# A change to a kernel

A Trainium2 kernel in raw Bass. Each change is traced through the code before it is run; then its result is given, and at the end why.

## The inputs

The reference program's inputs, by name, type and shape:

~~~text
L0_attn_x: float32 [2, 1024, 128]
L0_attn_Wq: float32 [128, 128]
L0_attn_bq: float32 [128]
L0_attn_Wk: float32 [128, 128]
L0_attn_bk: float32 [128]
L0_attn_Wv: float32 [128, 128]
L0_attn_bv: float32 [128]
L0_attn_Wp: float32 [128, 128]
L0_attn_bp: float32 [128]
L0_attn_rel_bias_table: float32 [32, 16]
L0_ffn_Wr: float32 [128, 8]
L0_ffn_norm_w: float32 [8, 128]
L0_ffn_Wg: float32 [8, 128, 256]
L0_ffn_Wu: float32 [8, 128, 256]
L0_ffn_Wd: float32 [8, 256, 128]
L0_ffn_f_norm: float32 [128]
L0_ffn_fWg: float32 [128, 64]
L0_ffn_fWu: float32 [128, 64]
L0_ffn_fWd: float32 [64, 128]
~~~

## The kernel

This version passes the check below. Parts that the changes do not touch are left out, as marked.

~~~python
from contextlib import ExitStack
import concourse.bass as bass
from concourse import mybir
F32 = mybir.dt.float32
BF16 = mybir.dt.bfloat16
U32 = mybir.dt.uint32
I32 = mybir.dt.int32
ALU = mybir.AluOpType
ACT = mybir.ActivationFunctionType
AX = mybir.AxisListType
P = 128
B, T, C = 2, 1024, 128
H, D = 16, 8
TPB = T // P
TT = B * TPB
HG = 4
NG = B * H // HG
CH = 4
NCH = TT // CH
CW = CH * P
NB = 32
NV = 3 * P
QK_ROWS = 9 * D
M_ROW = QK_ROWS
VW = 32
E_NUM, FF, F4, CAP = 8, 256, 64, 512
STACK_IN = 6 * 16
WARM_FIRST, WARM_STACK, WARM_SLOTS = 8, 8, 32
NBUF = 3
PBUF = 4
ROW = C + 4
SCALE = float(D) ** -0.5
LN_EPS, RMS_EPS = 1e-5, 1e-6
FAR = 1.0e6
BIG = 3.0e38
UNITS = [(0, 0), (0, 1), (0, 2), (0, 3), (1, 0), (1, 4), (1, 1), (1, 5), (1, 2), (1, 6), (1, 3), (1, 7)]
NU = len(UNITS)
SUNITS = [(0, (0, 1, 2, 3))] + [(t, hs) for t in (1, 2, 3) for hs in ((0, 1), (2, 3))] \
    + [(t, (g,)) for t in (4, 5, 6, 7) for g in range(HG)]
AV_LAG = 3
AV_AT = [0, 3, 1, 0, 4, 4, 3, 2, 3, 4, 3, 2]
Y_AT = (10, 4)
S_AT = [0, 0, 2, 3, 5, 7, 12, 13, 18, 21, 24, 25, 28, 30, 32, 34, 38, 40, 41, 44, 46, 48, 50]
M_AT = 58
def first_col(qb, kt):
    return max(0, kt - CH * qb) * P
def near(qb, kt):
    lo, hi = max(kt, CH * qb), min(kt + 2, CH * qb + CH)
    return (lo - CH * qb) * P, (hi - CH * qb) * P, (lo - kt) * P
NEAR = [n for n, u in enumerate(UNITS) if near(*u)[0] < near(*u)[1]]
NN = len(NEAR)
def s_offset(t, k):
    return k * (t + 1) * P if t < 2 else k * 512
SPANS = [(0, TPB), (TPB, TT)]
SPAN_ENDS = {end // CH - 1: i for i, (_, end) in enumerate(SPANS)}
SPAN_STARTS = {first: i for i, (first, _) in enumerate(SPANS)}
TOKENS_AT = {0: [("A", 0), ("A", 1)], 1: [("B", 0), ("B", 1)], 5: [("C", 0), ("C", 1)], 6: [("D", 0)],
             9: [("A", 2), ("X", 0), ("E", 0)], 10: [("NEAR", 10)], 11: [("NEAR", 11), ("B", 2)]}
LAST_NEAR = [10, 11]
N_FLIP = H * 2 * P // 512
TOKENS_LAST = [("A", 3), ("B", 3), ("F", 0), ("F", 1), ("C", 2), ("C", 3), ("D", 1), ("X", 1), ("E", 1),
               ("F", 2), ("F", 3), ("G", 0), ("G", 1), ("G", 2), ("G", 3)]
def exp_plan(last):
    out = []
    for u in range(NU):
        back = -1 if u < AV_LAG else 0
        tile = (u - AV_LAG) % NU
        items = [("ST", u, g) for g in range(HG)]
        av = [("AV", tile, back)]
        if tile == NU - 1 or tile == CH - 1:
            av.append(("EVAC", 1 if tile == NU - 1 else 0, back))
        items[AV_AT[u]:AV_AT[u]] = av
        if u == Y_AT[1]:
            items.append(("Y", 1, -1))
        if u == Y_AT[0] - 2 * last:
            items.append(("Y", 0, 0))
        out += items
    return out
def plan(prev, do_s, do_t, last):
    out = []
    for n, item in enumerate(exp_plan(last) + [None]):
        if do_s:
            out += [("S", su) for su in range(len(SUNITS)) if S_AT[su] == n]
            if n == M_AT:
                out.append(("M",))
        if n % 6 == 5 and n // 6 < N_FLIP and not do_t:
            out.append(("FLIP", n // 6))
        if item and do_t and (prev or item[0] == "ST" or item[-1] == 0):
            out.append(item)
        if last and item and item[0] == "ST" and item[2] == HG - 1:
            out += TOKENS_AT.get(item[1], [])
    if last:
        out += [("AV", t, 0) for t in range(NU - AV_LAG, NU)] + [("EVAC", 1, 0), ("Y", 1, 0)]
    return out
def positive(v):
    return not isinstance(v, int) or v > 0
def layer_kernel(nc, x, Wq, bq, Wk, bk, Wv, bv, Wp, bp, table, Wr, norm_w, Wg, Wu, Wd, f_norm,
                 fWg, fWu, fWd, c_wide, c_onehot, c_mask, c_rows, c_ones, out):
    ctx = ExitStack()
    with ctx:
        def sb(name, shape, dt=F32):
            return ctx.enter_context(nc.sbuf_tensor(name, shape, dt))
        def sem(name):
            return ctx.enter_context(nc.semaphore(name))
        q_parts = nc.dram_tensor("q_parts", [NG, 3, D, HG * T], BF16, kind="Internal")
        k_parts = nc.dram_tensor("k_parts", [NG, 3, D, HG * T], BF16, kind="Internal")
        g_vec = nc.dram_tensor("g_vec", [H, NV], F32, kind="Internal")
        r_vec = nc.dram_tensor("r_vec", [H, NV], BF16, kind="Internal")
        slots = nc.dram_tensor("slots", [E_NUM * CAP, ROW], F32, kind="Internal")
        ps_slot = ctx.enter_context(nc.psum_tensor("ps_slot", [P, 2, 1024], F32))
        ps_st = ctx.enter_context(nc.psum_tensor("ps_st", [P, 3, 512], F32))
        ps_av = ctx.enter_context(nc.psum_tensor("ps_av", [P, 512], F32))
        wide = sb("wide", [P, 2 * T + 5 * P + E_NUM + TT])
        cos_t, sin_t = wide[:, 0:T], wide[:, T:2 * T]
        ident = wide[:, 2 * T:2 * T + P]
        below = wide[:, 2 * T + P:2 * T + 2 * P]
        swap = wide[:, 2 * T + 2 * P:2 * T + 4 * P]
        flip = wide[:, 2 * T + 4 * P:2 * T + 5 * P]
        expert_no = wide[:, 2 * T + 5 * P:2 * T + 5 * P + E_NUM]
        token_no = wide[:, 2 * T + 5 * P + E_NUM:2 * T + 5 * P + E_NUM + TT]
        onehot = sb("onehot", [NB, 2 * NV])
        vmask = sb("vmask", [H, 2, NV])
        tab = sb("tab", [NB, H])
        ident_b = sb("ident_b", [P, P], BF16)
        flip_b = sb("flip_b", [P, P], BF16)
        below_b = sb("below_b", [P, P], BF16)
        ones_b = sb("ones_b", [P, P], BF16)
        x_sb = sb("x_sb", [P, TT, C])
        w_attn = sb("w_attn", [P, 8, C])
        bcol = sb("bcol", [P, 2])
        bcol_perm = sb("bcol_perm", [P, 4])
        bv_row = sb("bv_row", [P, C])
        bp_row = sb("bp_row", [P, C])
        stats = sb("stats", [P, TT, 6])
        mv = sb("mv", [P, TT, 2])
        rstd = sb("rstd", [P, 2, TT])
        newton = sb("newton", [P, 4, TT])
        q_stack = sb("q_stack", [P, NBUF, HG, T], BF16)
        k_stack = sb("k_stack", [P, NBUF, HG, T], BF16)
        v_all = sb("v_all", [P, NG, TPB * HG * D])
        v_grp = sb("v_grp", [P, NBUF, TPB, HG, VW])
        f_all = sb("f_all", [P, H * 2 * P])
        b_all = sb("b_all", [P, H * 2 * P], BF16)
        f_grp = sb("f_grp", [P, NBUF, HG, 2 * P])
        b_grp = sb("b_grp", [P, NBUF, HG, 2 * P], BF16)
        probs = sb("probs", [P, PBUF, HG, 512])
        neg_max = sb("neg_max", [P, HG, TPB])
        max_rest = sb("max_rest", [P, HG * TPB])
        max_parts = sb("max_parts", [P, 3, HG * TPB], BF16)
        max_rows = sb("max_rows", [3 * HG * TPB, P], BF16)
        y_raw = sb("y_raw", [P, 2, 512])
        y_rcp = sb("y_rcp", [P, 2, CH, HG])
# ... lines 153 to 171 left out
        def stack_floats(st, buf, n):
            return st[:, buf, :, :].rearrange("p g t -> p (g t)").bitcast(F32).rearrange("p (e f) -> p e f", e=n)
        wg_all, wu_all = stack_floats(q_stack, 2, E_NUM), stack_floats(k_stack, 2, E_NUM)
        wd_all = stack_floats(k_stack, 0, 2 * E_NUM)
        def col(i, n=1):
            return small[:, i * TT:(i + n) * TT].rearrange("p (t k) -> p t k", k=n)
# ... lines 178 to 290 left out
        def step_args(i):
            return [(2 + 3 * i + j, (2 + j) % NBUF, i + (2 + j) // NBUF) for j in range(3)]
        def slot_base(s):
            if isinstance(s, int) and s < 2:
                return 24 * s
            return 26 * s - 3
        def base_parity(s):
            return slot_base(s) % 2 if isinstance(s, int) else 1
        def flip_bank(j):
            return ps_st[:, j % 4, :] if j % 4 < 3 else ps_av[:, :]
        def load_tiles(eng, dst, vec):
            src = bass.AP(tensor=vec, offset=0, ap=[[1, P], [NV, H], [1, 2 * P]])
            eng.dma_start(dst[:, :].rearrange("p (h c) -> p h c", h=H), src).then_inc(toep_in, 16)
        def load_group(eng, dst, src, n, buf, sems):
            w = HG * 2 * P
            eng.dma_start(dst[:, buf, :, :].rearrange("p g c -> p (g c)"),
                          src[:, bass.ds((n % (H // HG)) * w, w)]).then_inc(sems[buf], 16)
        @block.sync
        def _(sp):
            for c in range(NCH):
                sp.dma_start(x_sb[:, c * CH:(c + 1) * CH, :], x_tiles[:, c * CH:(c + 1) * CH, :]).then_inc(x_in[c], 16)
                if c == 1:
                    for i, w in enumerate((Wq, Wk, Wv, Wp)):
                        sp.dma_start(w_attn[:, i, :], w[:, :]).then_inc(w_in, 16)
            def store_parts(c):
                for i, dst in enumerate((q_parts, k_parts)):
                    sp.wait_ge(part_lo, 2 * c + i + 1)
                    for a in range(3):
                        n0, tok = (c // 2) * 4, (c % 2) * CW
                        ap = bass.AP(tensor=dst, offset=(n0 * 3 + a) * HG * D * T + tok,
                                     ap=[[3 * HG * D * T, 4], [T, HG * D], [1, CW]])
                        sp.dma_start(ap, part_f[i][c % 2][:, a, :]).then_inc(parts_out[i][c % 2], 16)
# ... lines 323 to 340 left out
            def load_stack(n, buf):
                for a in range(3):
                    sp.dma_start(q_stack[24 * a:24 * a + 24, buf, :, :].rearrange("p g t -> p (g t)"),
                                 bass.AP(tensor=q_parts, offset=n * (3 * HG * D * T) + a * (HG * D * T),
                                         ap=[[0, 3], [HG * T, D], [1, HG * T]])).then_inc(stack_in[buf], 16)
                sp.dma_start(k_stack[0:QK_ROWS, buf, :, :].rearrange("p g t -> p (g t)"),
                             bass.AP(tensor=k_parts, offset=n * (3 * HG * D * T),
                                     ap=[[0, 3], [HG * T, 3 * D], [1, HG * T]])).then_inc(stack_in[buf], 16)
                sp.dma_start(q_stack[M_ROW:M_ROW + 3, buf, :, :].rearrange("p g t -> p (g t)").bitcast(F32),
                             c_ones[3:6, 0:HG * T // 2]).then_inc(stack_in[buf], 16)
                load_group(sp, b_grp, b_all, n, buf, stack_in)
# ... lines 352 to 365 left out
            def step(s, buf, fill, more=True):
                if more:
                    if positive(48 * (s - 1)):
                        sp.wait_ge(near_done, NN * (s - 1))
                        sp.sem_inc(stack_free, 1)
                    load_stack((s + 1) % NG, (buf + 1) % NBUF)
                    load_group(sp, f_grp, f_all, s + 1, (buf + 1) % NBUF, factors_in)
                sp.wait_ge(mrows_sb, s + 1)
                sp.dma_start(q_stack[M_ROW:M_ROW + 3, buf, :, :].rearrange("a g (t p) -> a (g t) p", p=P),
                             max_rows[:, :]).then_inc(mrows_in, 16)
# ... lines 376 to 384 left out
            def load_slots(e, i):
                src = slots[bass.ds(e * CAP, CAP), :].rearrange("(p j) c -> p j c", j=4)
                sp.dma_start(slot_in[i], src).then_inc(es_in[i], 16)
# ... lines 388 to 392 left out
            def more_slots(e, i):
                sp.wait_ge(ewt_done, 2 * (e - 1))
                sp.sem_inc(slots_free, 1)
                load_slots(e, i)
# ... lines 397 to 400 left out
        def _(pool):
# ... lines 402 to 431 left out
            def step(s, buf, fill, last=False):
                fbuf = (buf - 1) % NBUF
                pool.wait_ge(factors_in[fbuf], 16 * (fill + 1))
                for r, u in enumerate(NEAR):
                    if last and u in LAST_NEAR:
                        continue
                    qb, kt = UNITS[u]
                    lo, hi, fo = near(qb, kt)
                    pr = probs[:, u % PBUF, :, lo:hi]
                    pool.wait_ge(exp_done, 48 * (s - 1) + HG * (u + 1))
                    if fo == 0:
                        diag = probs[:, u % PBUF, :, lo:lo + P]
                        pool.sem_inc(tile_seen, 1)
                        pool.affine_select(out=diag, in_=diag, compare_op=ALU.is_ge, fill=0.0, base=0,
                                           pattern=[[0, HG], [1, P]], channel_multiplier=-1).then_inc(masked, 1)
                        pool.wait_ge(masked, TPB * (s - 1) + kt + 1)
                    pool.tensor_tensor(pr, pr, f_grp[:, fbuf, :, fo:fo + hi - lo], ALU.mult).then_inc(near_done, 1)
            step(1, 1, 0)
            with pool.Fori(0, 2) as i:
                for j, (s, buf, _) in enumerate(step_args(i)):
                    step(s, buf, i + (1 + j) // NBUF)
            step(NG, NG % NBUF, (NG - 1) // NBUF, last=True)
# ... lines 454 to 463 left out
            def add_rows(e, i):
                pool.wait_ge(eo_done, 5 * (e + 1))
                if positive(e):
                    pool.wait_ge(added, 64 * e)
                    pool.sem_inc(add_turn, 1)
                for j in range(4):
                    pool.indirect_dma_start(out[:, :], bass.IndirectOffsetOnAxis(ap=e_tok[:, i, j:j + 1], axis=0),
                                            e_out[i][:, j, :], None, bounds_check=B * T + CAP - 1,
                                            oob_is_err=True, compute_op=ALU.add).then_inc(added, 16)
# ... lines 473 to 479 left out
        def _(act):
# ... lines 481 to 488 left out
            def copy_xnT(c):
                act.wait_ge(xnT_ps, c + 1)
                if c >= 2:
                    act.wait_ge(v_ps, c - 1)
                act.activation(xnT[c % 2], ps_av[:, :], ACT.Copy).then_inc(xnT_sb, 1)
# ... lines 494 to 507 left out
            def copy_v(n, buf):
                act.activation(v_grp[:, buf, :, :, 0:D],
                               v_all[:, bass.ds(n, 1), :].rearrange("p a (t g d) -> p (a t) g d", g=HG, d=D),
                               ACT.Copy).then_inc(v_copied, 1)
            def token_exp(b):
                act.wait_ge(ex_ready, b + 1)
                part = col(16, 9)[:, SPANS[b][0]:SPANS[b][1], :]
                act.activation(part, part, ACT.Exp).then_inc(ex_done, 1)
            def step(s, buf, fill, prev=True, do_s=True, last=False):
                for what in plan(prev, do_s, True, last):
                    if what[0] == "X":
                        token_exp(what[1])
                    if what[0] == "M":
                        copy_v(s, buf)
                    if what[0] == "ST":
                        u, g = what[1:]
                        qb, kt = UNITS[u]
                        c0 = first_col(qb, kt)
                        if g == 0 and (u >= PBUF or positive(NU * (s - 1))):
                            act.wait_ge(av_done, NU * (s - 1) + u - PBUF + 1)
                        n = HG * u + g
                        act.wait_ge(scores, 48 * (s - 1) + n + 1)
                        act.activation(probs[:, u % PBUF, g, c0:512], ps_st[:, n % 3, c0:512], ACT.Exp,
                                       scale=SCALE).then_inc(exp_done, 1)
                    if what[0] == "EVAC":
                        qb, back = what[1:]
                        act.wait_ge(av_done, NU * (s + back) - (NU - 4 if qb == 0 else 0))
                        old = 2 * (s + back - 1) + (1 if qb else -1)
                        if positive(old):
                            act.wait_ge(y_rcp_done, old)
                        act.activation(y_raw[:, qb, :], ps_av[:, :], ACT.Copy).then_inc(y_evac, 1)
# ... lines 539 to 556 left out
            step(NG, NG % NBUF, 0, do_s=False, last=True)
            for kind, c in TOKENS_LAST:
                if kind == "X":
                    token_exp(c)
                elif kind == "F":
                    act.wait_ge(fgu_ps, c + 1)
                    if c >= 2:
                        act.wait_ge(f_act_done, c - 1)
                    act.activation(tmp_g[0:F4, c % 2, :], ps_st[0:F4, 2 * (c % 2), :], ACT.Gelu).then_inc(f_gelu, 1)
            def turned(e, i):
                act.wait_ge(eT_ps, e + 1)
                if positive(e - 1):
                    act.wait_ge(gu_ps, 2 * (e - 1))
                act.activation(slotT[i], ps_slot[:, 0, i * 512:(i + 1) * 512], ACT.Copy).then_inc(eT_sb, 1)
            def gelu(e, c):
                act.wait_ge(gu_ps, 2 * e + c + 1)
                if positive(2 * e + c - 1):
                    act.wait_ge(e_gated, 2 * e + c - 1)
                act.activation(tmp_g[:, c, :], ps_st[:, c, :], ACT.Gelu).then_inc(e_gelu, 1)
# ... lines 576 to 594 left out
        def _(pe):
            def keep_warm(n):
                some = wide[:, 2 * T:2 * T + 2 * P].bitcast(BF16)
                with pe.Fori(0, n):
                    pe.matmul(ps_av[:, :], ones_b[:, :], some, start=True, stop=True)
# ... lines 600 to 612 left out
            def turn_xn(c):
                pe.wait_ge(xn_done, CH * (c + 1))
                if c >= 1:
                    pe.wait_ge(xnT_sb, c)
                for t in range(CH):
                    mm = pe.transpose(ps_av[:, t * P:(t + 1) * P], xn[c % 2][:, t, :], ident)
                mm.then_inc(xnT_ps, 1)
# ... lines 620 to 636 left out
            def s_unit(s, buf, k, slot, su):
                t, heads = SUNITS[su]
                w = (t + 1) * P
                if positive(k - 1):
                    pe.wait_ge(slot_used, k - 1)
                for j, g in enumerate(heads):
                    o = s_offset(t, j)
                    b0 = max(0, (t - 1) * P)
# ... lines 645 to 655 left out
            def token_unit(what, k, slot):
                kind, c = what
                unit_at[what] = k
                pe.wait_ge(slot_used, k - 1)
                if kind == "A":
                    if c >= 2:
                        pe.wait_ge(slot_used, unit_at["Y", c % 2] + 1)
                    for t in range(CH):
                        mm = pe.transpose(ps_slot[:, slot, t * P:(t + 1) * P],
                                          y_all[:, c * CH + t, :, :].rearrange("p a c -> p (a c)"), ident)
                elif kind == "B":
                    pe.wait_ge(slot_used, unit_at["A", c] + 1)
                    for t in range(CH):
                        mm = pe.matmul(ps_slot[:, slot, t * P:(t + 1) * P], yT[c % 2][:, t * P:(t + 1) * P],
                                       w_attn[:, 3, :], start=True, stop=True)
                elif kind == "C":
                    pe.wait_ge(u_done, CH * (c + 1))
                    for t in range(CH):
                        mm = pe.transpose(ps_slot[:, slot, t * P:(t + 1) * P], u_rows[:, c * CH + t, 0:C], ident)
                elif kind == "D":
                    first, end = SPANS[c]
                    for t in range(end - first):
                        tile = first + t
                        if tile % CH == 0:
                            pe.wait_ge(slot_used, unit_at["C", tile // CH] + 1)
                        mm = pe.matmul(ps_slot[:, slot, t * E_NUM:(t + 1) * E_NUM], uT[:, tile * P:(tile + 1) * P],
                                       router[:, :], start=True, stop=True)
                else:
                    pe.wait_ge(sel_done, c + 1)
                    first, end = SPANS[c]
                    w = (end - first) * E_NUM
                    pe.matmul(ps_slot[:, slot, 0:w], below_b[:, :], sel_b[:, first * E_NUM:end * E_NUM],
                              start=True, stop=False)
                    for t in range(1, end):
                        lo = max(first, t)
                        mm = pe.matmul(ps_slot[:, slot, (lo - first) * E_NUM:w], ones_b[:, :],
                                       sel_b[:, (lo - t) * E_NUM:(end - t) * E_NUM], start=False, stop=(t == end - 1))
                mm.then_inc(slot_full, 1)
            def step(s, buf, fill, prev=True, do_s=True, do_t=True, last=False):
# ... lines 695 to 699 left out
                for what in plan(prev, do_s, do_t, last):
                    if what[0] == "ST":
# ... lines 702 to 709 left out
                        pe.matmul(ps_st[:, n % 3, c0:512], k_stack[:, tbuf, g, kt * P:(kt + 1) * P],
                                  q_stack[:, tbuf, g, qb * 512 + c0:qb * 512 + 512],
                                  start=True, stop=True).then_inc(scores, 1)
                    elif what[0] == "AV":
                        u, back = what[1:]
                        qb, kt = UNITS[u]
# ... lines 716 to 718 left out
                        if last and back == 0 and u in LAST_NEAR:
                            pe.wait_ge(last_near_done, LAST_NEAR.index(u) + 1)
                        elif u in NEAR:
                            pe.wait_ge(near_done, NN * n + NEAR.index(u) + 1)
                        else:
                            pe.wait_ge(exp_done, 48 * n + HG * (u + 1))
                        if u in (0, 4) and positive(2 * n + (u == 4)):
                            pe.wait_ge(y_evac, 2 * n + (1 if u == 4 else 0))
                        if u == 0:
                            pe.wait_ge(v_copied, n + 1)
                        for g in range(HG):
                            mm = pe.matmul(ps_av[32 * g:32 * g + VW, c0:512], v_grp[:, vb, kt, g, :],
                                           probs[:, u % PBUF, g, c0:512], start=(u in (0, 4)), stop=(u in (3, 11)),
                                           skip_group_check=True)
                        mm.then_inc(av_done, 1)
                    elif what[0] == "FLIP":
                        j = what[1]
                        if j >= 4:
                            pe.wait_ge(flip_sb, j - 3)
                        pe.matmul(flip_bank(j), flip, f_all[:, j * 512:(j + 1) * 512], start=True, stop=True).then_inc(flip_ps, 1)
                    elif what[0] == "S":
                        s_unit(s, buf, k + n_slot, (slot + n_slot) % 2, what[1])
                        n_slot += 1
                    elif what[0] == "Y":
                        qb, back = what[1:]
                        if last and back == 0:
                            unit_at["Y", qb] = k + n_slot
                        pe.wait_ge(y_evac, 2 * (s - 1 + back) + qb + 1)
                        pe.wait_ge(slot_used, k + n_slot - 1)
                        for t in range(CH):
                            mm = pe.transpose(ps_slot[:, (slot + n_slot) % 2, t * P:(t + 1) * P],
                                              y_raw[:, qb, t * P:(t + 1) * P], ident)
                        mm.then_inc(slot_full, 1)
                        n_slot += 1
                    elif what[0] in "ABCDE":
                        token_unit(what, k + n_slot, (slot + n_slot) % 2)
                        n_slot += 1
                    elif what[0] == "M":
                        pe.wait_ge(msplit, 4 * (s + 1))
                        pe.wait_ge(slot_used, k + n_slot - 1)
                        pe.transpose(ps_slot[0:3 * HG * TPB, (slot + n_slot) % 2, 0:P // 2].bitcast(BF16),
                                     max_parts[:, :, :].rearrange("p a n -> p (a n)"), ident_b[:, :]).then_inc(slot_full, 1)
                        n_slot += 1
                return k + n_slot
            pe.wait_ge(rope_half, 4 * NCH)
            pe.wait_ge(v_done, NCH)
            pe.wait_ge(vec_done, 2)
            pe.wait_ge(toep_in, 32)
            pe.wait_ge(ones_in, 16)
            pe.wait_ge(xnT_sb, NCH)
            keep_warm(WARM_STACK)
            step(0, 0, 0, prev=False, do_t=False)
            pe.wait_ge(flip_sb, N_FLIP)
            step(1, 1, 0, prev=False)
            with pe.Fori(0, 2) as i:
                for a in step_args(i):
                    step(*a)
            k = step(NG, NG % NBUF, 0, do_s=False, last=True)
            for what in TOKENS_LAST:
                kind, c = what
                if kind == "F":
                    if c == 0:
                        pe.wait_ge(fw_done, 1)
                        pe.wait_ge(exp_done, 48 * NG)
                        pe.wait_ge(y_evac, 2 * NG)
                        pe.wait_ge(slot_used, unit_at["C", 1] + 1)
                    if c >= 2:
                        pe.wait_ge(f_act_done, c - 1)
                    up = ps_st[0:F4, 1, :] if c % 2 == 0 else ps_av[0:F4, :]
                    pe.matmul(ps_st[0:F4, 2 * (c % 2), :], fw[:, 0:F4], uT[:, c * CW:(c + 1) * CW], start=True, stop=True)
                    pe.matmul(up, fw[:, F4:2 * F4], uT[:, c * CW:(c + 1) * CW], start=True, stop=True).then_inc(fgu_ps, 1)
                elif kind == "G":
                    pe.wait_ge(slot_used, k)
                    pe.wait_ge(f_act_done, c + 1)
                    for t in range(CH):
                        tile = c * CH + t
                        mm = pe.matmul(ps_slot[:, tile // 8, (tile % 8) * C:(tile % 8 + 1) * C],
                                       f_act[c][0:F4, t * P:(t + 1) * P], fw[0:F4, 2 * F4:2 * F4 + C],
                                       start=True, stop=True)
                    mm.then_inc(f_ps, 1)
                elif kind != "X":
                    token_unit(what, k, k % 2)
                    k += 1
            def turn(e, i, n):
                pe.wait_ge(es_in[i], 16 * (n + 1))
                if positive(e - 1):
                    pe.wait_ge(eT_sb, e - 1)
                for j in range(4):
                    mm = pe.transpose(ps_slot[:, 0, i * 512 + j * P:i * 512 + (j + 1) * P], slot_in[i][:, j, 0:C], ident)
                mm.then_inc(eT_ps, 1)
            def gate_up(e, i, c):
                pe.wait_ge(eT_sb, e + 1)
                pe.wait_ge(ew_done, 2 * (e + 1))
                if positive(2 * e + c - 1):
                    pe.wait_ge(e_gated, 2 * e + c - 1)
                pe.matmul(ps_st[:, c, :], wgu[i][:, c * P:(c + 1) * P], slotT[i], start=True, stop=True)
                up = ps_st[:, 2, :] if c == 0 else ps_av[:, :]
                pe.matmul(up, wgu[i][:, FF + c * P:FF + (c + 1) * P], slotT[i], start=True,
                          stop=True).then_inc(gu_ps, 1)
            def down(e, i):
                pe.wait_ge(e_gated, 2 * (e + 1))
                for j in range(4):
                    for c in range(2):
                        mm = pe.matmul(ps_slot[:, 1, i * 512 + j * C:i * 512 + (j + 1) * C],
                                       gated[i][:, c, j * P:(j + 1) * P],
                                       wd_all[:, bass.ds(2 * e + c, 1), :].rearrange("p a c -> p (a c)"),
                                       start=(c == 0), stop=(c == 1))
                mm.then_inc(eo_ps, 1)
            keep_warm(WARM_SLOTS)
            pe.wait_ge(base_done, TT // 2)
            turn(0, 0, 0)
            gate_up(0, 0, 0)
            turn(1, 1, 0)
            gate_up(0, 0, 1)
            pe.wait_ge(base_done, TT)
            with pe.Fori(0, E_NUM // 2 - 1) as k:
                gate_up(2 * k + 1, 1, 0)
                down(2 * k, 0)
                turn(2 * k + 2, 0, k + 1)
                gate_up(2 * k + 1, 1, 1)
                gate_up(2 * k + 2, 0, 0)
                down(2 * k + 1, 1)
                turn(2 * k + 3, 1, k + 1)
                gate_up(2 * k + 2, 0, 1)
            gate_up(E_NUM - 1, 1, 0)
            down(E_NUM - 2, 0)
            gate_up(E_NUM - 1, 1, 1)
            down(E_NUM - 1, 1)
        @block.vector
        def _(dve):
            dve.wait_ge(c_in, 48)
            dve.tensor_copy(ident_b[:, :], ident).then_inc(const_b, 1)
            dve.tensor_copy(flip_b[:, :], flip).then_inc(const_b, 1)
            dve.tensor_copy(below_b[:, :], below).then_inc(const_b, 1)
            own = [0]
            def after(ins):
                own[0] += 1
                ins.then_inc(in_order, 1)
                dve.wait_ge(in_order, own[0])
            def rsqrt(dst, v, t):
                after(dve.tensor_scalar(dst.bitcast(U32), v.bitcast(U32), 1, None, ALU.logical_shift_right))
                after(dve.tensor_scalar(dst.bitcast(I32), dst.bitcast(I32), -1.0, float(0x5F3759DF), ALU.mult, ALU.add))
                for _ in range(3):
                    after(dve.tensor_tensor(t, dst, dst, ALU.mult))
                    after(dve.scalar_tensor_tensor(out=t, in0=t, scalar=-0.5, in1=v, op0=ALU.mult, op1=ALU.mult))
                    after(dve.scalar_tensor_tensor(out=dst, in0=t, scalar=1.5, in1=dst, op0=ALU.add, op1=ALU.mult))
            stat_count = [0]
            def norm_stats(src, tiles):
                for t in tiles:
                    dve.bn_stats(stats[:, t, :], src[:, t, :]).then_inc(st_done, 1)
                stat_count[0] += len(tiles)
                dve.wait_ge(st_done, stat_count[0])
                for t in tiles:
                    dve.bn_aggr(mv[:, t, :], stats[:, t, :]).then_inc(mv_done, 1)
                dve.wait_ge(mv_done, stat_count[0])
            def first_norm(tiles):
                norm_stats(x_sb, tiles)
                r, n = slice(tiles[0], tiles[-1] + 1), len(tiles)
                after(dve.tensor_scalar(newton[:, 0, 0:n], mv[:, r, 1], LN_EPS, None, ALU.add))
                rsqrt(rstd[:, 0, r], newton[:, 0, 0:n], newton[:, 1, 0:n])
            def normalise(c):
                if c >= 2:
                    dve.wait_ge(xnT_ps, c - 1)
                for t in range(CH):
                    tile = c * CH + t
                    dve.tensor_scalar(xn[c % 2][:, t, :], x_sb[:, tile, :], mv[:, tile, 0:1], rstd[:, 0, tile:tile + 1],
                                      ALU.subtract, ALU.mult).then_inc(xn_done, 1)
            dve.wait_ge(x_in[0], 16)
            dve.wait_ge(x_in[1], 16)
            first_norm(range(TPB))
            normalise(0)
            normalise(1)
# ... lines 891 to 897 left out
            dve.wait_ge(x_in[3], 16)
            first_norm(range(TPB, TT))
            dve.wait_ge(bswap_sb, 1)
            dve.wait_ge(rope_in, 32)
# ... lines 902 to 924 left out
            def step(s, buf, fill, prev=True, do_s=True, do_t=True, last=False):
                k, slot = slot_base(s), base_parity(s)
                n_slot, n_max = 0, 0
                for what in plan(prev, do_s, do_t, last):
                    if what[0] == "NEAR":
                        u = what[1]
                        lo, hi, fo = near(*UNITS[u])
                        dve.wait_ge(exp_done, 48 * (s - 1) + HG * (u + 1))
                        pr = probs[:, u % PBUF, :, lo:hi]
                        dve.scalar_tensor_tensor(out=pr, in0=pr, scalar=BIG,
                                                 in1=f_grp[:, (buf - 1) % NBUF, :, fo:fo + hi - lo],
                                                 op0=ALU.min, op1=ALU.mult).then_inc(last_near_done, 1)
                    if what[0] not in "SYMABCDE":
                        continue
                    here = (slot + n_slot) % 2
                    if what[0] in "ABCDE":
                        token_unit(what, k + n_slot, here)
                    elif what[0] == "S":
                        t, heads = SUNITS[what[1]]
                        w = (t + 1) * P
                        pitch = s_offset(t, 1)
                        src = ps_slot[:, here, 0:pitch * len(heads)].rearrange("p (g w) -> p g w", w=pitch)[:, :, 0:w] \
                            if len(heads) > 1 else ps_slot[:, here, 0:w]
                        dve.wait_ge(slot_full, k + n_slot + 1)
                        dve.tensor_reduce(neg_max[:, heads[0]:heads[-1] + 1, t], src, AX.X, ALU.max,
                                          negate=True).then_inc(slot_used, 1)
                        n_max += 1
                        if n_max == len(SUNITS):
                            flat = neg_max[:, :, :].rearrange("p g t -> p (g t)")
                            dve.wait_ge(slot_used, k + n_slot + 1)
                            dve.tensor_copy(max_parts[:, 0, :], flat).then_inc(msplit, 1)
                            dve.wait_ge(msplit, 4 * s + 1)
                            dve.tensor_tensor(max_rest[:, :], flat, max_parts[:, 0, :], ALU.subtract).then_inc(msplit, 1)
                            dve.wait_ge(msplit, 4 * s + 2)
                            dve.tensor_copy(max_parts[:, 1, :], max_rest[:, :]).then_inc(msplit, 1)
                            dve.wait_ge(msplit, 4 * s + 3)
                            dve.tensor_tensor(max_parts[:, 2, :], max_rest[:, :], max_parts[:, 1, :],
                                              ALU.subtract).then_inc(msplit, 1)
                    elif what[0] == "M":
                        dve.wait_ge(slot_full, k + n_slot + 1)
                        if positive(16 * s):
                            dve.wait_ge(mrows_in, 16 * s)
                        dve.tensor_copy(max_rows[:, :], ps_slot[0:3 * HG * TPB, here, 0:P // 2].bitcast(BF16))\
                           .then_inc(mrows_sb, 1)
                        dve.wait_ge(mrows_sb, s + 1)
                        dve.sem_inc(slot_used, 1)
                    else:
                        qb, back = what[1:]
                        n = s - 1 + back
                        src = ps_slot[:, here, 0:512].rearrange("p (t g c) -> p t g c", t=CH, g=HG)
                        dve.wait_ge(slot_full, k + n_slot + 1)
                        dve.reciprocal(y_rcp[:, qb, :, :], src[:, :, :, D]).then_inc(y_rcp_done, 1)
                        dve.wait_ge(y_rcp_done, 2 * n + qb + 1)
                        hg = n % (H // HG)
                        dst = y_all[:, bass.ds((n // (H // HG)) * TPB + CH * qb, CH), bass.ds(hg, 1), :]
                        rc = y_rcp[:, qb, :, :].rearrange("p t (g a) -> p t g a", a=1)
                        rc = bass.AP(tensor=rc.tensor, offset=rc.offset, ap=[list(a) for a in rc.ap[:-1]] + [[0, D]])
                        dve.tensor_tensor(dst.rearrange("p t a (g d) -> p t (a g) d", g=HG), src[:, :, :, 0:D], rc,
                                          ALU.mult).then_inc(slot_used, 1)
                    n_slot += 1
                return k + n_slot
            def wide_col(a, n):
                return bass.AP(tensor=a.tensor, offset=a.offset, ap=[list(d) for d in a.ap[:-1]] + [[0, n]])
            RINV, W1, W2, S1, OVF, IDX1, IDX2, BASE1, BASE2, POS1, POS2, O1, O2, SUM = range(14)
            EXPS, ONE1, ONE2, LG = 16, 25, 33, 41
            def token_unit(what, k, slot):
                kind, c = what
                src = ps_slot[:, slot, 0:CW]
                dve.wait_ge(slot_full, k + 1)
                if kind == "A":
                    dve.tensor_copy(yT[c % 2], src).then_inc(slot_used, 1)
                elif kind == "B":
                    x_c = x_sb[:, c * CH:(c + 1) * CH, :]
                    dve.wait_ge(xb_done, 1)
                    dve.tensor_tensor(x_c, src.rearrange("p (t c) -> p t c", t=CH), x_c, ALU.add).then_inc(slot_used, 1)
                    dve.wait_ge(slot_used, k + 1)
                    norm_stats(x_sb, range(c * CH, (c + 1) * CH))
                    if c in SPAN_ENDS:
                        second_norm(*SPANS[SPAN_ENDS[c]])
                elif kind == "C":
                    dve.tensor_copy(uT[:, c * CW:(c + 1) * CW], src).then_inc(slot_used, 1)
                elif kind == "D":
                    choose(c, k, ps_slot[:, slot, 0:(SPANS[c][1] - SPANS[c][0]) * E_NUM])
                    if c == 1:
                        probabilities(c)
                else:
                    if c == 0:
                        probabilities(c)
                    positions(c, k, ps_slot[:, slot, 0:(SPANS[c][1] - SPANS[c][0]) * E_NUM])
            def second_norm(first, end):
                r, n = slice(first, end), end - first
                v, t = newton[:, 0:2, 0:n], newton[:, 2:4, 0:n]
                dve.tensor_scalar(v[:, 0, :], mv[:, r, 1], LN_EPS, None, ALU.add)
                after(dve.tensor_scalar(v[:, 1, :], mv[:, r, 1], 1.0 + RMS_EPS, LN_EPS * RMS_EPS, ALU.mult, ALU.add))
                rsqrt(rstd[:, :, r], v, t)
                for i in range(first, end):
                    dve.tensor_scalar(u_rows[:, i, 0:C], x_sb[:, i, :], mv[:, i, 0:1], rstd[:, 1, i:i + 1],
                                      ALU.subtract, ALU.mult).then_inc(u_done, 1)
                rinv = small[:, RINV * TT:(RINV + 1) * TT][:, r]
                after(dve.tensor_tensor(t[:, 0, :], rstd[:, 0, r], rstd[:, 1, r], ALU.mult))
                after(dve.tensor_tensor(rinv, t[:, 0, :], v[:, 1, :], ALU.mult))
            def views(b):
                r = slice(*SPANS[b])
                return (lambda i: small[:, i * TT:(i + 1) * TT][:, r],
                        lambda i: small[:, i * TT:(i + 1) * TT][:, r].rearrange("p (t a) -> p t a", a=1),
                        lambda i: col(i, 8)[:, r, :])
            def choose(b, k, logits):
                arr, arr3, arr8 = views(b)
                r = slice(*SPANS[b])
                ins = dve.tensor_tensor(arr8(LG), logits.rearrange("p (t e) -> p t e", e=E_NUM),
                                        wide_col(arr3(RINV), E_NUM), ALU.mult)
                ins.then_inc(slot_used, 1)
                dve.wait_ge(slot_used, k + 1)
                first, end = SPANS[b]
                for t in range(first, end):
                    ins = dve.max(mx8[:, t, :], arr8(LG)[:, t - first, :])
                after(ins)
                for t in range(first, end):
                    ins = dve.max_index(ix8[:, t, :], mx8[:, t, :], arr8(LG)[:, t - first, :])
                ex = col(EXPS, 9)[:, r, :]
                dve.tensor_tensor(ex[:, :, 0:8], arr8(LG), wide_col(mx8[:, r, 0:1], E_NUM), ALU.subtract)
                after(dve.tensor_tensor(ex[:, :, 8:9], mx8[:, r, 1:2], mx8[:, r, 0:1], ALU.subtract))
                dve.sem_inc(ex_ready, 1)
                dve.tensor_copy(arr3(IDX1), ix8[:, r, 0:1])
                after(dve.tensor_copy(arr3(IDX2), ix8[:, r, 1:2]))
                eno = bass.AP(tensor=expert_no.tensor, offset=expert_no.offset,
                              ap=[list(expert_no.ap[0]), [0, end - first], [1, E_NUM]])
                dve.tensor_tensor(arr8(ONE1), wide_col(arr3(IDX1), E_NUM), eno, ALU.is_equal)
                after(dve.tensor_tensor(arr8(ONE2), wide_col(arr3(IDX2), E_NUM), eno, ALU.is_equal))
                dve.tensor_tensor(sel_b[:, first * E_NUM:end * E_NUM].rearrange("p (t e) -> p t e", e=E_NUM),
                                  arr8(ONE1), arr8(ONE2), ALU.add).then_inc(sel_done, 1)
                urow = u_rows[:, r, :]
                for idx_i in (IDX1, IDX2):
                    dve.tensor_scalar(arr(idx_i + 2), arr(idx_i), float(CAP), None, ALU.mult)
                dve.tensor_copy(urow[:, :, C + 2:C + 3], arr3(IDX1))
                dve.tensor_copy(urow[:, :, C + 3:C + 4], token_no[:, r].rearrange("p (t a) -> p t a", a=1))
            def probabilities(b):
                arr, arr3, arr8 = views(b)
                r = slice(*SPANS[b])
                dve.wait_ge(ex_done, b + 1)
                after(dve.tensor_reduce(arr(SUM), col(EXPS, 9)[:, r, 0:8], AX.X, ALU.add))
                after(dve.reciprocal(arr(W1), arr(SUM)))
                after(dve.tensor_tensor(arr3(W2), col(EXPS, 9)[:, r, 8:9], arr3(W1), ALU.mult))
            def positions(b, k, counts):
                arr, arr3, arr8 = views(b)
                r = slice(*SPANS[b])
                pos = counts.rearrange("p (t e) -> p t e", e=E_NUM)
                dve.tensor_tensor(arr8(ONE1), arr8(ONE1), pos, ALU.mult)
                after(dve.tensor_tensor(arr8(ONE2), arr8(ONE2), pos, ALU.mult))
                dve.sem_inc(slot_used, 1)
                dve.tensor_reduce(arr(POS1), arr8(ONE1), AX.X, ALU.add)
                after(dve.tensor_reduce(arr(POS2), arr8(ONE2), AX.X, ALU.add))
                dve.tensor_scalar(arr(O1), arr(POS1), float(CAP), None, ALU.is_ge)
                dve.tensor_scalar(arr(O2), arr(POS2), float(CAP), None, ALU.is_ge)
                dve.tensor_tensor(arr(BASE1), arr(BASE1), arr(POS1), ALU.add)
                after(dve.tensor_tensor(arr(BASE2), arr(BASE2), arr(POS2), ALU.add))
                dve.tensor_tensor(arr(OVF), arr(O1), arr(O2), ALU.max)
                dve.scalar_tensor_tensor(out=slot_no[:, 0, r], in0=arr(O1), scalar=FAR, in1=arr(BASE1),
                                         op0=ALU.mult, op1=ALU.add)
                after(dve.scalar_tensor_tensor(out=slot_no[:, 1, r], in0=arr(O2), scalar=FAR, in1=arr(BASE2),
                                               op0=ALU.mult, op1=ALU.add))
                urow = u_rows[:, r, :]
                for n, w_i in enumerate((W1, W2)):
                    ins = dve.scalar_tensor_tensor(out=urow[:, :, C + n:C + n + 1], in0=arr3(OVF), scalar=0.0,
                                                   in1=arr3(w_i), op0=ALU.is_equal, op1=ALU.mult)
                after(ins)
                dve.sem_inc(rows_ready, 1)
            step(0, 0, 0, prev=False, do_t=False)
            step(1, 1, 0, prev=False)
            with dve.Fori(0, 2) as i:
                for a in step_args(i):
                    step(*a)
            dve.wait_ge(v_copied, NG)
            dve.wait_ge(factors_in[(NG - 1) % NBUF], 16 * ((NG - 1) // NBUF + 1))
            dve.wait_ge(fw_in, 48)
            dve.wait_ge(late_in, 64)
            dve.tensor_scalar(fw[:, 0:2 * F4], fw[:, 0:2 * F4], fn_col[:, 0:1], None, ALU.mult).then_inc(fw_done, 1)
            k = step(NG, NG % NBUF, 0, do_s=False, last=True)
            for what in TOKENS_LAST:
                if what[0] in "ABCDE":
                    token_unit(what, k, k % 2)
                    k += 1
            def arr(i):
                return small[:, i * TT:(i + 1) * TT]
            def arr3(i):
                return small[:, i * TT:(i + 1) * TT].rearrange("p (t a) -> p t a", a=1)
            def fallback_act(c):
                dve.wait_ge(f_gelu, c + 1)
                up = ps_st[0:F4, 1, :] if c % 2 == 0 else ps_av[0:F4, :]
                dve.tensor_tensor(f_act[c][0:F4, :], tmp_g[0:F4, c % 2, :], up, ALU.mult).then_inc(f_act_done, 1)
            for c in (0, 1):
                fallback_act(c)
            after(dve.tensor_tensor(arr3(S1), u_rows[:, :, C:C + 1], u_rows[:, :, C + 1:C + 2], ALU.add))
            after(dve.tensor_scalar(arr(S1), arr(S1), 1.0, None, ALU.add))
            after(dve.tensor_tensor(arr(S1), arr(S1), arr(RINV), ALU.mult))
            for t in range(TT):
                dve.scalar_tensor_tensor(out=x1[:, t, :], in0=u_rows[:, t, 0:C], scalar=arr(S1)[:, t:t + 1],
                                         in1=x1[:, t, :], op0=ALU.mult, op1=ALU.add).then_inc(base1, 1)
                if t in (CH, 2 * CH):
                    fallback_act(1 + t // CH)
            dve.wait_ge(f_ps, NCH)
            for t in range(TT):
                dve.wait_ge(base1, t + 1)
                dve.scalar_tensor_tensor(out=x1[:, t, :], in0=ps_slot[:, t // 8, (t % 8) * C:(t % 8 + 1) * C],
                                         scalar=arr(OVF)[:, t:t + 1], in1=x1[:, t, :], op0=ALU.mult,
                                         op1=ALU.add).then_inc(base_done, 1)
            def fold_norm(e, i):
                if positive(e - 1):
                    dve.wait_ge(gu_ps, 2 * (e - 1))
                for half, src in ((0, wg_all), (1, wu_all)):
                    dve.tensor_scalar(wgu[i][:, half * FF:(half + 1) * FF],
                                      src[:, bass.ds(e, 1), :].rearrange("p a f -> p (a f)"),
                                      e_norm[:, bass.ds(e, 1)], None, ALU.mult).then_inc(ew_done, 1)
            def weights_of_rows(e, i, n):
                dve.wait_ge(es_in[i], 16 * (n + 1))
                dve.wait_ge(eT_ps, e + 1)
                if positive(e - 1):
                    dve.wait_ge(eo_done, 5 * (e - 1))
                a1, a2 = slot_in[i][:, :, C], slot_in[i][:, :, C + 1]
                dve.tensor_copy(e_row_tok[:, i, :], slot_in[i][:, :, C + 3]).then_inc(ewt, 1)
                dve.tensor_scalar(e_wt[:, i, 0, :], slot_in[i][:, :, C + 2], expert_no[:, bass.ds(e, 1)], None,
                                  ALU.is_equal).then_inc(ewt, 1)
                dve.tensor_tensor(e_wt[:, i, 1, :], a1, a2, ALU.subtract).then_inc(ewt, 1)
                dve.wait_ge(ewt, 3 * e + 3)
                dve.tensor_tensor(e_wt[:, i, 2, :], e_wt[:, i, 0, :], e_wt[:, i, 1, :], ALU.mult).then_inc(ewt_done, 1)
                dve.wait_ge(ewt_done, 2 * e + 1)
                dve.tensor_tensor(e_wt[:, i, 2, :], e_wt[:, i, 2, :], a2, ALU.add).then_inc(ewt_done, 1)
                dve.wait_ge(ewt_done, 2 * e + 2)
            def gate(e, i, c):
                dve.wait_ge(e_gelu, 2 * e + c + 1)
                up = ps_st[:, 2, :] if c == 0 else ps_av[:, :]
                dve.tensor_tensor(gated[i][:, c, :], tmp_g[:, c, :], up, ALU.mult).then_inc(e_gated, 1)
            def scale_rows(e, i):
                dve.wait_ge(eo_ps, e + 1)
                if positive(e - 1):
                    dve.wait_ge(added, 64 * (e - 1))
                dve.tensor_copy(e_tok[:, i, :], e_row_tok[:, i, :]).then_inc(eo_done, 1)
                for j in range(4):
                    dve.tensor_scalar(e_out[i][:, j, :], ps_slot[:, 1, i * 512 + j * C:i * 512 + (j + 1) * C], e_wt[:, i, 2, j:j + 1], None,
                                      ALU.mult).then_inc(eo_done, 1)
            dve.wait_ge(ew_in, 48)
            fold_norm(0, 0)
            fold_norm(1, 1)
            weights_of_rows(0, 0, 0)
            gate(0, 0, 0)
            weights_of_rows(1, 1, 0)
            gate(0, 0, 1)
            fold_norm(2, 0)
            gate(1, 1, 0)
            scale_rows(0, 0)
            gate(1, 1, 1)
            weights_of_rows(2, 0, 1)
            fold_norm(3, 1)
            gate(2, 0, 0)
            scale_rows(1, 1)
            gate(2, 0, 1)
            weights_of_rows(3, 1, 1)
# ... lines 1182 to 1211 left out
    def bucket(n):
        big = 16 + int(math.log(max(n, 1) / 16) / math.log(8) * 16) if n >= 16 else n
        return min(big, NB - 1)
# ... lines 1215 to 1230 left out
_INS = ["L0_attn_x", "L0_attn_Wq", "L0_attn_bq", "L0_attn_Wk", "L0_attn_bk", "L0_attn_Wv", "L0_attn_bv",
        "L0_attn_Wp", "L0_attn_bp", "L0_attn_rel_bias_table", "L0_ffn_Wr", "L0_ffn_norm_w", "L0_ffn_Wg",
        "L0_ffn_Wu", "L0_ffn_Wd", "L0_ffn_f_norm", "L0_ffn_fWg", "L0_ffn_fWu", "L0_ffn_fWd"]
def kernel(**inputs):
# ... lines 1235 to 1240 left out
    for name, a in [(n, inputs[n]) for n in _INS] + list(shape_constants().items()):
        a = _np.ascontiguousarray(a)
        arrays[f"in_{name}_dram"] = a
        args.append(nc.dram_tensor(f"in_{name}_dram", a.shape, _mybir.dt.from_np(a.dtype), kind="ExternalInput").ap())
    args.append(nc.dram_tensor("out_0_dram", (B * T + CAP, C), _mybir.dt.float32, kind="ExternalOutput").ap())
# ... lines 1246 to 1249 left out
~~~

## The check

Each version is built for the chip and then run in the instruction-level simulator with its race detector on. The run must end, and the outputs must be finite and agree with the reference within bounds. A version can fail by a data race, a semaphore race, a deadlock, NaN or inf, wrong values, a read of memory that it has not written, or a refusal by the build. The simulator fills memory that was never written with NaN and refuses most reads of bytes that still belong to an earlier tile.

## Change 1, to the kernel above

~~~diff
--- before.py
+++ after.py
@@ -51,14 +51,14 @@
 NN = len(NEAR)
 def s_offset(t, k):
     return k * (t + 1) * P if t < 2 else k * 512
-SPANS = [(0, TPB), (TPB, TT)]
-SPAN_ENDS = {end // CH - 1: i for i, (_, end) in enumerate(SPANS)}
+SPANS = [(0, TPB), (TPB, TPB + CH), (TPB + CH, TT)]
 SPAN_STARTS = {first: i for i, (first, _) in enumerate(SPANS)}
 TOKENS_AT = {0: [("A", 0), ("A", 1)], 1: [("B", 0), ("B", 1)], 5: [("C", 0), ("C", 1)], 6: [("D", 0)],
              9: [("A", 2), ("X", 0), ("E", 0)], 10: [("NEAR", 10)], 11: [("NEAR", 11), ("B", 2)]}
 LAST_NEAR = [10, 11]
 N_FLIP = H * 2 * P // 512
-TOKENS_LAST = [("A", 3), ("B", 3), ("F", 0), ("F", 1), ("C", 2), ("C", 3), ("D", 1), ("X", 1), ("E", 1),
+TOKENS_LAST = [("A", 3), ("N", 1), ("B", 3), ("C", 2), ("D", 1), ("X", 1), ("F", 0), ("N", 2), ("E", 1),
+               ("F", 1), ("C", 3), ("D", 2), ("X", 2), ("E", 2),
                ("F", 2), ("F", 3), ("G", 0), ("G", 1), ("G", 2), ("G", 3)]
 def exp_plan(last):
     out = []
@@ -999,13 +999,13 @@
                     dve.tensor_tensor(x_c, src.rearrange("p (t c) -> p t c", t=CH), x_c, ALU.add).then_inc(slot_used, 1)
                     dve.wait_ge(slot_used, k + 1)
                     norm_stats(x_sb, range(c * CH, (c + 1) * CH))
-                    if c in SPAN_ENDS:
-                        second_norm(*SPANS[SPAN_ENDS[c]])
+                    if c == 1:
+                        second_norm(*SPANS[0])
                 elif kind == "C":
                     dve.tensor_copy(uT[:, c * CW:(c + 1) * CW], src).then_inc(slot_used, 1)
                 elif kind == "D":
                     choose(c, k, ps_slot[:, slot, 0:(SPANS[c][1] - SPANS[c][0]) * E_NUM])
-                    if c == 1:
+                    if c >= 1:
                         probabilities(c)
                 else:
                     if c == 0:
@@ -1101,7 +1101,9 @@
             dve.tensor_scalar(fw[:, 0:2 * F4], fw[:, 0:2 * F4], fn_col[:, 0:1], None, ALU.mult).then_inc(fw_done, 1)
             k = step(NG, NG % NBUF, 0, do_s=False, last=True)
             for what in TOKENS_LAST:
-                if what[0] in "ABCDE":
+                if what[0] == "N":
+                    second_norm(*SPANS[what[1]])
+                elif what[0] in "ABCDE":
                     token_unit(what, k, k % 2)
                     k += 1
             def arr(i):
~~~

### Trace

1. The hunks, in order.
   - Hunk 1a: `SPANS` goes from two spans to three: (0,8), (8,12), (12,16). `SPAN_ENDS` is deleted. `SPAN_STARTS` becomes {0:0, 8:1, 12:2}.
   - Hunk 1b: `TOKENS_LAST` is reordered. It gains the new kind `("N", 1)`, `("N", 2)` and the units `("D", 2)`, `("X", 2)`, `("E", 2)`. The list drives PE, ACT and DVE, with semaphores `slot_full`, `slot_used`, `sel_done`, `ex_ready`, `ex_done` and `rows_ready`, and the two halves of `ps_slot`.
   - Hunk 2: DVE `token_unit` calls `second_norm(*SPANS[0])` after B 1 only, and `probabilities(c)` after every D with c >= 1.
   - Hunk 3: the DVE tail loop handles "N" by calling `second_norm(*SPANS[what[1]])`, with no change to `k`.

2. Span arithmetic. With TPB = 8, CH = 4 and TT = 16, the old `SPAN_ENDS` was {1:0, 3:1}. B 1 still normalises tiles 0..7, as before. Tiles 8..11 and 12..15 are now left to N 1 and N 2. `second_norm(8, 12)` uses `newton[:, 0:2, 0:4]` and `newton[:, 2:4, 0:4]`, inside the [P, 4, 16] buffer. `rstd[:, :, 8:12]` and `small[...][:, 8:12]` are also in range.

3. Do the inputs of N 1 exist on DVE? It reads `mv[:, 8:12, 1]` and `x_sb[:, 8..11, :]`. B 2 sits in `TOKENS_AT[11]`, so it is handled inside the last `step`. B 2 waits `dve.wait_ge(slot_used, k + 1)` after its add, and `norm_stats` ends with `dve.wait_ge(mv_done, stat_count[0])`. The stats are therefore written and waited for. The previous use of `newton`, in `second_norm(0, 8)`, closed with `after(...)`. N 1 on DVE is ordered.

4. Counts of `u_done`: B 1 gives 8, N 1 gives 12, N 2 gives 16. PE's C 2 waits `u_done, CH * (c + 1)` = 12 and C 3 waits 16. In DVE order, N 1 precedes C 2, and N 2 precedes C 3. B 3 precedes N 2, so the stats of tiles 12..15 exist. For D 1, tile 8 looks up `unit_at["C", 2]`, and for D 2, tile 12 looks up `unit_at["C", 3]`. Both keys are set earlier in the list, so these dependencies are satisfiable.

5. How does each engine treat the new kind "N"?
   - ACT: its tail loop has `if kind == "X"` and `elif kind == "F"`, so N is skipped.
   - DVE: `if what[0] == "N": second_norm(...)`, and `k` is unchanged.
   - PE: the loop is unchanged by the diff. It has `if kind == "F"`, `elif kind == "G"`, then `elif kind != "X": token_unit(what, k, k % 2); k += 1`. The string "N" differs from "X", so PE calls `token_unit(("N", 1), k, k % 2)` and advances `k`.

6. What does PE's `token_unit` do with it? The branches are "A", "B", "C", "D" and then a bare `else`, which is the E work. For N 1 it issues `pe.wait_ge(slot_used, k - 1)`, then `pe.wait_ge(sel_done, c + 1)`, which is `sel_done >= 2`. Matmuls of `below_b` and `ones_b` with `sel_b` into `ps_slot` follow, and then `mm.then_inc(slot_full, 1)`.

7. Numbers. Part of `step` on PE is left out, but the value can be formed from DVE's printed `step`. `slot_base(8)` = 26*8 - 3 = 205. The last step has these slot units: Y(1,-1), Y(0,0), ten token units (A0, A1, B0, B1, C0, C1, D0, A2, E0, B2) and Y(1,0). That is 13, so `k` = 218.
   - PE A 3: k = 218, half 0. It waits `slot_used >= 217`, then `unit_at["Y", 1] + 1` = 218. It sets `slot_full` to 219.
   - PE N 1: k = 219, half 1. It waits `slot_used >= 218`, which is met, then `sel_done >= 2`.

8. Can `sel_done` reach 2 there? Its printed increment is in `choose`: `arr8(ONE1), arr8(ONE2), ALU.add).then_inc(sel_done, 1)`. `choose` runs once per D unit. D 0 in `TOKENS_AT[6]` brings it to 1. The second increment comes from D 1, which stands after B 3 and C 2 in `TOKENS_LAST`.

9. DVE side, from 218. A 3 waits `slot_full >= 219` (met), copies to `yT[1]` and sets `slot_used` to 219. N 1 runs `second_norm(8, 12)`, which waits only on its own `in_order`. B 3 has k = 219 and waits `slot_full >= 220`. The next PE instruction that can give 220 is at the end of N 1's matmuls, behind the blocked `sel_done` wait. B 3's own transposed product, C 2 and D 1 all follow N 1 in PE's program.

10. Could the issue order of PE get past the block? The wait stands in PE's own instruction stream. The Trainium skill describes each engine as having one stream, with TensorE pulling only weight loads ahead, while matmuls stay in program order. B 3's matmuls therefore cannot run before N 1's wait. The cycle is: PE waits for DVE's D 1; DVE's D 1 is behind B 3; B 3 waits for PE's second tail unit.

11. ACT meanwhile. After the last step, its first relevant tail item is X 1, with `act.wait_ge(ex_ready, 2)`. `ex_ready` is incremented inside `choose` too, so it stays at 1 and ACT also stops. ACT cannot release PE, because it increments neither `sel_done` nor `slot_full` in the printed lines.

12. Could an unseen increment of `sel_done` help? The printed protocol has one per `choose`, and the PE wait `sel_done, c + 1` for E 0 and E 1 fits that count. The left-out ranges are not in the hunks and are not guessed at.

13. Would the build object earlier? N 1 on PE forms `w` = 4*8 = 32 columns of `ps_slot`. Its matmul loop runs t = 1..11, with `lo = max(8, t)` and `sel_b[:, (lo - t) * 8:(12 - t) * 8]`, all in bounds. For t = 11, `lo` = 11, giving columns 24..32 and `sel_b[:, 0:8]`. N 2 is similar, with end 16. No printed use of `SPAN_ENDS` remains. Uses in the left-out lines cannot be seen.

14. Remaining places, briefly. `ex_ready` and `ex_done` for b = 2 pair with X 2 on ACT, and X 2 stands between D 2 and E 2. Yet DVE calls `probabilities(2)` in D 2, after `choose(2)` has raised `ex_ready` to 3, so that pair would close. F 0 waits on `unit_at["C", 1] + 1`, a key set in the step. F 2 waits `f_act_done >= 1`, and DVE gives it in `fallback_act(0)` after its token loop. PE reaches F 2 only after E 2, so no second cycle arises from F. The waits on `rows_ready` in Pool are left out. Even if N 1 were passed, PE's `k` would run one ahead of DVE's, so B 3 would read half 1 while PE wrote half 0. Execution does not get that far.

15. Weighing. The block at PE N 1 is met on every schedule, because `sel_done` is capped at 1 until PE itself issues B 3, C 2 and D 1. The value mismatch of step 14 lies behind it. Before the block, the changed DVE work (N 1) is ordered and reads written data, so no race or NaN is found ahead of it. The forecast is a hang: PE on `sel_done >= 2`, DVE on `slot_full >= 220`, ACT on `ex_ready >= 2`.

Verdict before the run: it deadlocks (chance of passing: 2 in 100).

### Result

The version deadlocked.

~~~text
DeadlockException: Deadlock detected!
simulate(): machine quiescent with 35 timeline(s) still parked — deadlock:
  core 0 I-1922: parked on SemWait { wait: SyncWait { sync_type: semaphore, id: 166, ant_name: Some("ex_ready"), wait_mode: sem_ge_imm, wait_value: Some(2), wait_reg: None }, receive_overhead_ns: 8 }
  core 0 I-211: parked on SemWait { wait: SyncWait { sync_type: semaphore, id: 180, ant_name: Some("dispatched"), wait_mode: sem_ge_imm, wait_value: Some(512), wait_reg: None }, receive_overhead_ns: 0 }
  core 0 I-4181: parked on SemWait { wait: SyncWait { sync_type: semaphore, id: 168, ant_name: Some("sel_done"), wait_mode: sem_ge_imm, wait_value: Some(2), wait_reg: None }, receive_overhead_ns: 29 }
[cut]
~~~

## Trying a fix

Step 5 found it: the tensor loop's `elif kind != "X"` takes "N" as a unit. The message's `sel_done` wait for 2 is step 7's block and `ex_ready` 2 is step 11's. The cut list hides the vector wait. That loop must skip "N" without advancing `k`.

~~~diff
--- before.py
+++ after.py
@@ -797,5 +797,5 @@
                                        start=True, stop=True)
                     mm.then_inc(f_ps, 1)
-                elif kind != "X":
+                elif kind not in ("X", "N"):
                     token_unit(what, k, k % 2)
                     k += 1
~~~

With "N" skipped, both engines number A 3, B 3, C 2, D 1, E 1, C 3, D 2, E 2 from 218 to 225. N 1 and N 2 raise `u_done` to 12 and 16 before C 2 and C 3 are handled, and X 1 and X 2 pair with their `choose` calls. The main risk is a left-out use of the spans, likely a Pool wait on `rows_ready`, or a buffer alias hidden there. Chance of passing: 85 in 100.

The patched version passed the check.

The run confirms that once PE skips "N", the three spans and the new order pass the check; the patched version was not run on a chip. It cures the fault, adds no wait and gives up no part of the change. The forecast's risk of a left-out use of the spans was a guess, and no failure came of it. The other printed tail loops already skip "N" or handle it, so the code shows no further place to mend.

## Why change 1 failed

The rule comes from the code: PE's tail loop gives every kind except "F", "G" and "X" to `token_unit`, whose bare `else` is the E work. Before the change this was safe because `TOKENS_LAST` held no other kinds than those three and "A" to "E". A chip would be harmed too (not run): these are real semaphore waits, and the Trainium skill's page on debugging hangs lists an unsatisfiable set of waits as a usual cause.

The trace in hindsight. The forecast was right, and by the real cause. Step 5 decided it, by putting "N" through each engine's dispatch, and steps 6 to 9 gave the waits; their numbers hold on a recount.

The doubt in step 12 about an unseen increment of `sel_done` is settled by the parked wait, and the doubt in step 13 about a build refusal by the run itself. Step 7 took PE's `k` from DVE's printed `step`, since PE's own opening lines are left out. The second fault in step 14, PE's `k` one ahead of DVE's, is absent from the patched version, where "N" no longer advances `k`.

To carry over. When a new kind is added to a work list that several engines walk, put it through each engine's dispatch, above all negative tests such as `kind != "X"` and bare `else` branches, and recount the shared unit counter on every engine.
